# A change to a kernel

A Trainium2 kernel in Tile for eight cores. Each change is traced through the code before it is run; then its result is given, and at the end why.

## The inputs

From the reference program:

~~~python
kernel_name = 'mk_vit_tower_d1_tok_img1024_r4_e381e9'
~~~

The reference program's inputs, by name, type and shape, before any split over the cores:

~~~text
x: bfloat16 [64, 3, 96, 96]
L0_tok_W: bfloat16 [256, 768]
L0_tok_b: bfloat16 [256]
L0_tok_cls_token: bfloat16 [1, 1, 256]
L0_tok_pos_embedding: bfloat16 [1, 37, 256]
L0_attn_Wq: bfloat16 [256, 1024]
L0_attn_bq: bfloat16 [1024]
L0_attn_Wk: bfloat16 [256, 1024]
L0_attn_bk: bfloat16 [1024]
L0_attn_Wv: bfloat16 [256, 1024]
L0_attn_bv: bfloat16 [1024]
L0_attn_Wo: bfloat16 [1024, 256]
L0_attn_bo: bfloat16 [256]
L0_ffn_q_node_w: bfloat16 [15, 256]
L0_ffn_q_node_b: bfloat16 [15]
L0_ffn_q_w1: bfloat16 [16, 256, 64]
L0_ffn_q_b1: bfloat16 [16, 64]
L0_ffn_q_w2: bfloat16 [16, 64, 256]
L0_ffn_q_b2: bfloat16 [16, 256]
L0_ffn_k_node_w: bfloat16 [15, 256]
L0_ffn_k_node_b: bfloat16 [15]
L0_ffn_k_w1: bfloat16 [16, 256, 64]
L0_ffn_k_b1: bfloat16 [16, 64]
L0_ffn_k_w2: bfloat16 [16, 64, 256]
L0_ffn_k_b2: bfloat16 [16, 256]
L0_ffn_v_node_w: bfloat16 [15, 256]
L0_ffn_v_node_b: bfloat16 [15]
L0_ffn_v_w1: bfloat16 [16, 256, 64]
L0_ffn_v_b1: bfloat16 [16, 64]
L0_ffn_v_w2: bfloat16 [16, 64, 256]
L0_ffn_v_b2: bfloat16 [16, 256]
~~~

## The kernel

This version passes the check below.

~~~python
import concourse.bass as bass
import concourse.tile as tile
from concourse import mybir
from concourse.masks import make_identity
from concourse.kernels.custom_comms.mesh import tile_mesh_allgather_device
BF = mybir.dt.bfloat16
F32 = mybir.dt.float32
I32 = mybir.dt.int32
AF = mybir.ActivationFunctionType
OP = mybir.AluOpType
AX = mybir.AxisListType
CORES = ("core_a", "core_b", "hbm")
FFN = ("q", "k", "v")
EPS = 1e-5
MAGIC, K1, K2 = float(0x5F1FFFF9), 2.38924456, 0.703952253
def input_shard_spec():
    return {"x": (CORES, None, None, None)}
def kernel(tc, ins, outs):
    nc = tc.nc
    out = outs[0][:]
    ins = {k: v[:] for k, v in ins.items()}
    vec, act, pe, pool, sp = nc.vector, nc.scalar, nc.tensor, nc.gpsimd, nc.sync
    p = "L0_tok_", "L0_attn_", "L0_ffn_"
    W, Wb, cls, pos = (ins[p[0] + n] for n in ("W", "b", "cls_token", "pos_embedding"))
    A = {n: ins[p[1] + n] for n in ("Wq", "bq", "Wk", "bk", "Wv", "bv", "Wo", "bo")}
    Fi = {f: {n: ins[f"{p[2]}{f}_{n}"] for n in ("node_w", "node_b", "w1", "b1", "w2", "b2")} for f in FFN}
    with tc.sbuf_pool(name="const", bufs=1) as cp, tc.sbuf_pool(name="work", bufs=2) as wp, \
            tc.psum_pool(name="ps", bufs=8) as pp:
        def psum(shape, dt, name):
            return pp.tile(shape, dt, name=name, tag="ps")
        xs = [cp.tile([72, 1536], BF, name=f"xs{h}") for h in range(2)]
        Ws = cp.tile([128, 2, 768], BF, name="Ws")
        rows = cp.tile([18, 128], BF, name="rows")
        posr = cp.tile([39, 256], BF, name="posr")
        zx = cp.tile([128, 512], BF, name="zx")
        ident = cp.tile([128, 128], BF, name="ident")
        vec.memset(zx[:], 0.0)
        dummy = cp.tile([128, 1], F32, name="dummy")
        act.activation(dummy[:], zx[:, 0:1], AF.Exp)
        make_identity(nc, ident[:])
        def xload(h):
            sp.dma_start(out=xs[h][:], in_=ins["x"][4 * h:4 * h + 4].rearrange("b c (hp ph) w -> (b c hp) (ph w)", ph=16))
        xload(0)
        for t in range(2):
            sp.dma_start(out=Ws[:, t], in_=W[128 * t:128 * t + 128, :])
        xload(1)
        act.dma_start(out=posr[0:37, :], in_=pos[0])
        act.dma_start(out=posr[37:38, :], in_=Wb.unsqueeze(0))
        act.dma_start(out=posr[38:39, :], in_=cls[0])
        sel = cp.tile([39, 3, 37], BF, name="sel")
        pool.memset(sel[:], 0.0)
        pool.affine_select(out=sel[:], in_=sel[:], pattern=[[0, 3], [-1, 37]], compare_op=OP.not_equal, fill=1.0, base=0, channel_multiplier=1)
        pool.affine_select(out=sel[:, :, 1:37], in_=sel[:, :, 1:37], pattern=[[0, 3], [0, 36]], compare_op=OP.not_equal, fill=1.0, base=-37, channel_multiplier=1)
        pool.affine_select(out=sel[:, :, 0:1], in_=sel[:, :, 0:1], pattern=[[0, 3], [0, 1]], compare_op=OP.not_equal, fill=1.0, base=-38, channel_multiplier=1)
        ident32 = cp.tile([128, 128], F32, name="ident32")
        pool.tensor_copy(ident32[:], ident[:])
        ones = cp.tile([128, 128], F32, name="ones")
        pool.memset(ones[:], 1.0 / 256.0)
        bc = cp.tile([128, 128], F32, name="bc")
        pool.memset(bc[:], 0.5 * K2 / 32.0)
        gm = cp.tile([128, 4], F32, name="gm")
        pool.memset(gm[:], 0.0)
        for k in range(4):
            pool.memset(gm[32 * k:32 * k + 32, k:k + 1], 1.0)
        H = range(2)
        xT = [cp.tile([128, 3, 8, 37], BF, name=f"xT{f}") for f in H]
        xhi = [cp.tile([128, 2, 8, 37], BF, name=f"xhi{l}") for l in range(2)]
        xlo = [cp.tile([128, 2, 8, 37], BF, name=f"xlo{l}") for l in range(2)]
        k32 = cp.tile([128, 8, 296], F32, name="k32")
        h2 = cp.tile([128, 2, 8, 37], F32, name="h2")
        hidv = [cp.tile([128, 8, 4, 64], BF, name=f"hidv{h}") for h in H]
        q2 = [cp.tile([128, 2, 175], BF, name=f"q2_{h}") for h in H]
        P = [cp.tile([128, 2, 128], BF, name=f"P{h}") for h in H]
        for f in H:
            vec.memset(xT[f][:, :, :, 0:1], 0.0)
        def rowload(q, a, b, src):
            q.dma_start(out=rows[a:b, :], in_=src.rearrange("(t p) -> t p", p=128))
        rowload(sp, 0, 8, A["bq"])
        rowload(sp, 8, 16, A["bk"])
        rowload(sp, 16, 18, A["bo"])
        Wt = {n: cp.tile([128, 2, 1024], BF, name=n) for n in ("Wq", "Wk", "Wv")}
        sp.dma_start(out=Wt["Wv"][:], in_=A["Wv"].rearrange("(c p) n -> p c n", p=128))
        bvb = cp.tile([128, 1024], BF, name="bvb")
        sp.dma_start(out=bvb[:], in_=A["bv"].partition_broadcast(128))
        for n in ("Wq", "Wk"):
            sp.dma_start(out=Wt[n][:], in_=A[n].rearrange("(c p) n -> p c n", p=128))
        nws = cp.tile([45, 256], BF, name="nws")
        nbs = cp.tile([45, 1], BF, name="nbs")
        b1s = cp.tile([128, 3, 8], BF, name="b1s")
        b2x = cp.tile([128, 3, 256], BF, name="b2x")
        M = [cp.tile([128, 3, 4, 64], BF, name=f"M{h}") for h in H]
        dif = cp.tile([128, 15], F32, name="dif")
        mhalf = cp.tile([128, 1], F32, name="mhalf")
        pool.memset(mhalf[:], -0.5)
        Wo = cp.tile([128, 8, 256], BF, name="Wo")
        sp.dma_start(out=Wo[:], in_=A["Wo"].rearrange("(t p) n -> p t n", p=128))
        w1, w2 = {}, {}
        for f in FFN:
            w1[f] = cp.tile([128, 2, 1024], BF, name=f"w1{f}")
            w2[f] = cp.tile([128, 8, 256], BF, name=f"w2{f}")
        def w1load(f):
            for c in range(2):
                sp.dma_start(out=w1[f][:, c, :].rearrange("p (l h) -> p l h", l=16),
                             in_=Fi[f]["w1"][:, c * 128:(c + 1) * 128, :].rearrange("l p h -> p l h"))
        def w2load(f):
            sp.dma_start(out=w2[f][:], in_=Fi[f]["w2"].rearrange("l h o -> (l h) o").rearrange("(p j) o -> p j o", j=8))
        w1load("q")
        WT = cp.tile([128, 6, 256], BF, name="WT")
        rT = cp.tile([128, 18], F32, name="rT")
        hh = cp.tile([128, 2, 8, 37], F32, name="hh")
        def warm(n):
            d = psum([128, 512], F32, "warm")
            for _ in range(n):
                pe.matmul(d[:], lhsT=zx[:, 0:128], rhs=zx[:], start=True, stop=True)
        xp = [[cp.tile([72, 6, 8, 16], BF, name=f"xp{h}{f}", tag=f"xp{h}{f}") for f in H] for h in H]
        def relay(h):
            xv = xs[h][:].rearrange("p (ph w) -> p ph w", w=96)
            for hf in range(2):
                vec.tensor_copy(xp[h][hf][:], xv[:, hf * 8:(hf + 1) * 8, :].rearrange("p a (w b) -> p w a b", w=6))
        def xtrans(h):
            for hf in range(2):
                pt = psum([128, 6, 72], BF, "pt")
                for w in range(6):
                    pe.transpose(pt[:, w, :].rearrange("p (c b q) -> p b c q", c=3, b=4), xp[h][hf][:, w].rearrange("p a b -> p (a b)"), ident[0:72, 0:72])
                dst = xT[hf][:, :, 4 * h:4 * h + 4, 1:37].rearrange("p c b (q w) -> p c b q w", w=6)
                (act.copy if h or hf else vec.tensor_copy)(dst, pt[:].rearrange("p w (c b q) -> p c b q w", c=3, q=6))
        def wtrans(t):
            for k in range(0, 6, 3):
                wps = psum([128, 3, 128], BF, "wps")
                for m in range(3):
                    pe.transpose(wps[:, m, :], Ws[:, t, (k + m) * 128:(k + m + 1) * 128], ident[:])
                (act.copy, vec.tensor_copy)[k // 3](WT[:, k:k + 3, t * 128:(t + 1) * 128], wps[:])
        tiles = [(0, 3), (3, 3), (6, 2)]
        rows_of = [37 * n for _, n in tiles]
        def feat(x, g):
            a, n = tiles[g]
            return x[:, a:a + n, :].rearrange("p i n -> p (i n)")
        def embed(g):
            T = rows_of[g]
            ps = psum([128, 256], F32, "eps")
            for hf in range(2):
                for c in range(3):
                    pe.matmul(ps[0:T], lhsT=feat(xT[hf][:, c], g), rhs=WT[:, 2 * c + hf, :], start=c + hf == 0, stop=False)
            pe.matmul(ps[0:T], lhsT=sel[:].rearrange("p i n -> p (i n)")[:, 0:T], rhs=posr[:], start=False, stop=True)
            return ps
        hs = [wp.tile([128, 256], F32, name=f"hs{g}", bufs=1) for g in range(3)]
        def hsave(g, ps):
            T = rows_of[g]
            act.copy(hs[g][0:T], ps[0:T])
        def ln1(g, ps):
            T = rows_of[g]
            st = wp.tile([128, 6], F32, name="bst")
            mv, v, r = (wp.tile([128, n], F32, name=f"l{n}", tag=f"l{k}") for k, n in enumerate((2, 1, 1)))
            vec.bn_stats(st[0:T], ps[0:T])
            vec.bn_aggr(mv[0:T], st[0:T])
            vec.tensor_scalar(v[0:T], mv[0:T, 1:2], EPS, None, OP.add)
            pool.tensor_tensor(r[0:T], v[0:T], mhalf[0:T], OP.pow)
            return g, ps, mv, r
        def ln1a(g, ps, mv, r):
            T = rows_of[g]
            xh = wp.tile([128, 256], F32, name="xh")
            vec.tensor_scalar(xh[0:T], ps[0:T], mv[0:T, 0:1], r[0:T], OP.subtract, OP.mult)
            return xh
        def trans(g, src, name):
            T = rows_of[g]
            tp = psum([128, 2, 128], F32, name)
            for c in range(2):
                pe.transpose(tp[:, c, 0:T], src[0:T, c * 128:(c + 1) * 128], ident32[0:T, 0:T])
            return tp[:, :, 0:T].rearrange("p c (i n) -> p c i n", n=37)
        def ln1b(g, tv):
            a, n = tiles[g]
            act.copy(xhi[0][:, :, a:a + n, :], tv)
            vec.tensor_tensor(xlo[0][:, :, a:a + n, :], tv, xhi[0][:, :, a:a + n, :], OP.subtract)
        def hcopy(g, tv):
            a, n = tiles[g]
            act.copy(hh[:, :, a:a + n, :], tv)
        def smalls():
            rps = psum([128, 18], BF, "rps")
            pe.transpose(rps[:], rows[:], ident[0:18, 0:18])
            vec.tensor_copy(rT[:], rps[:])
        lnt = {}
        sqs = [cp.tile([128, 2, 4, 37], F32, name=f"sq{h}") for h in H]
        def square(h, t):
            act.activation(sqs[h][:, t], h2[:, t, 4 * h:4 * h + 4], AF.Square)
        def ln2_stats(h):
            src = [h2[:, t, 4 * h:4 * h + 4] for t in range(2)]
            sq = sqs[h]
            st = psum([128, 2, 37], F32, "st")
            for s in range(2):
                for t in range(2):
                    for k in range(4):
                        rhs = sq[:, t, k] if s else src[t][:, k]
                        pe.matmul(st[32 * k:32 * k + 32, s], lhsT=ones[:, 0:32], rhs=rhs, start=t == 0, stop=t == 1, tile_position=(0, 32 * k))
            mb = psum([128, 4, 37], F32, "mb")
            for t in range(2):
                pe.matmul(mb[:], lhsT=ones[:], rhs=src[t], start=t == 0, stop=t == 1)
            m2 = wp.tile([128, 37], F32, name="sm")
            act.activation(m2[:], st[:, 0], AF.Square)
            lnt[h] = src, st, mb, m2
        def ln2_chain(h):
            src, st, mb, m2 = lnt[h]
            v, y, t1 = (wp.tile([128, 37], F32, name=f"s{n}") for n in "vyt")
            yb = wp.tile([128, 4, 37], F32, name="yb")
            R = wp.tile([128, 4, 37], F32, name="R")
            vec.scalar_tensor_tensor(v[:], st[:, 1], EPS, m2[:], OP.add, OP.subtract)
            vec.tensor_scalar(y[:].bitcast(I32), v[:].bitcast(I32), -0.5, MAGIC, OP.mult, OP.add)
            vec.tensor_tensor(t1[:], y[:], y[:], OP.mult)
            vec.tensor_tensor(t1[:], t1[:], v[:], OP.mult)
            vec.scalar_tensor_tensor(y[:], t1[:], K1, y[:], OP.subtract, OP.mult)
            vec.scalar_tensor_tensor(t1[:], y[:], K2 * K2, y[:], OP.mult, OP.mult)
            vec.tensor_tensor(t1[:], t1[:], v[:], OP.mult)
            vec.tensor_tensor(yb[:], y[:].unsqueeze(1).to_broadcast([128, 4, 37]), gm[:].unsqueeze(2).to_broadcast([128, 4, 37]), OP.mult)
            vec.scalar_tensor_tensor(R[:], t1[:].unsqueeze(1).to_broadcast([128, 4, 37]), 3.0, yb[:], OP.subtract, OP.mult)
            return R
        def ln2_center(h):
            src, st, mb, m2 = lnt[h]
            hc = wp.tile([128, 2, 4, 37], F32, name="hc")
            for t in range(2):
                vec.tensor_tensor(hc[:, t], src[t], mb[:], OP.subtract)
            return hc
        def ln2_apply(h, R, hc):
            bps = psum([128, 4, 37], F32, "bps")
            pe.matmul(bps[:], lhsT=bc[:], rhs=R[:], start=True, stop=True)
            d = slice(4 * h, 4 * h + 4)
            for t in range(2):
                vec.tensor_tensor(hc[:, t], hc[:, t], bps[:], OP.mult)
                act.copy(xhi[1][:, t, d], hc[:, t])
            for t in range(2):
                vec.tensor_tensor(xlo[1][:, t, d], hc[:, t], xhi[1][:, t, d], OP.subtract)
        q32 = cp.tile([128, 8, 8, 37], F32, name="q32")
        s32 = [cp.tile([128, 8, 4, 37], F32, name=f"s32_{e}") for e in range(2)]
        def qk():
            for t in range(8):
                for nm in ("Wq", "Wk"):
                    ps = psum([128, 8, 37], F32, "qps")
                    n = 0
                    for c in range(2):
                        for xx in (xhi, xlo):
                            pe.matmul(ps[:], lhsT=Wt[nm][:, c, t * 128:(t + 1) * 128], rhs=xx[0][:, c], start=n == 0, stop=n == 3)
                            n += 1
                    if nm == "Wq":
                        act.activation(q32[:, t], ps[:], AF.Identity, bias=rT[:, t:t + 1])
                    else:
                        vec.tensor_scalar(k32[:, t], ps[:].rearrange("p i n -> p (i n)"), rT[:, 8 + t:9 + t], None, OP.add)
                if t in (3, 5, 7):
                    scores(t - 3)
                if t in (5, 7):
                    attnv(t - 5)
            scores(6)
        def scores(t0):
            ps = [psum([128, 2, 4, 37], F32, f"sps{e}") for e in range(2)]
            for t in range(t0, t0 + 2):
                for pr in range(4):
                    for i in range(2):
                        a = (2 * pr + i) * 37
                        for e in range(2):
                            r = slice(64 * e, 64 * e + 64)
                            pe.matmul(ps[e][64 * i:64 * i + 37, t - t0, pr, :], lhsT=k32[r, t, a:a + 37], rhs=q32[r, t, 2 * pr + i, :], start=True, stop=True)
            for e in range(2):
                act.activation(s32[e][0:37, t0:t0 + 2], ps[e][0:37], AF.Copy, scale=0.125)
                vec.tensor_scalar(s32[e][64:101, t0:t0 + 2], ps[e][64:101], 0.125, None, OP.mult)
        vd = [cp.tile([128, 1024], F32, name=f"vd{g}", tag=f"vd{g}") for g in range(3)]
        v32 = [cp.tile([128, 1024], F32, name=f"v32_{pr}") for pr in range(4)]
        def vproj(g, us=(0, 1)):
            T = rows_of[g]
            for u in us:
                ps = psum([128, 512], F32, "vps")
                n = 0
                for c in range(2):
                    for xx in (xhi, xlo):
                        pe.matmul(ps[0:T], lhsT=feat(xx[0][:, c], g), rhs=Wt["Wv"][:, c, u * 512:(u + 1) * 512], start=n == 0, stop=n == 3)
                        n += 1
                vec.tensor_tensor(vd[g][0:T, u * 512:(u + 1) * 512], ps[0:T], bvb[0:T, u * 512:(u + 1) * 512], OP.add)
        def vmove(g):
            a, n = tiles[g]
            for k in range(n):
                b = a + k
                if k or b % 2:
                    sp.dma_start(out=v32[b // 2][64 * (b % 2):64 * (b % 2) + 37, :], in_=vd[g][37 * k:37 * k + 37, :])
        def values(b):
            for g, (a, n) in enumerate(tiles):
                if a == b and b % 2 == 0:
                    return vd[g][0:37]
            return v32[b // 2][64 * (b % 2):64 * (b % 2) + 37]
        ohi = cp.tile([128, 8, 8, 37], BF, name="ohi")
        olo = cp.tile([128, 8, 8, 37], BF, name="olo")
        def attnv(t0):
            ps = [psum([128, 2, 4, 37], F32, f"ops{i}") for i in range(2)]
            for t in range(t0, t0 + 2):
                for pr in range(4):
                    for i in range(2):
                        for e in range(2):
                            r = slice(64 * i, 64 * i + 37)
                            c0 = (2 * t + e) * 64
                            pe.matmul(ps[i][64 * e:64 * e + 64, t - t0, pr, :], lhsT=values(2 * pr + i)[:, c0:c0 + 64], rhs=s32[e][r, t, pr, :], start=True, stop=True)
            for i in range(2):
                hi, lo = (o[:, t0:t0 + 2].rearrange("p t (pr i) n -> p t pr i n", i=2)[:, :, :, i] for o in (ohi, olo))
                act.copy(hi, ps[i][:])
                vec.tensor_tensor(lo, ps[i][:], hi, OP.subtract)
        wops = {}
        def wo(h, c, ts):
            if ts[0] == 0:
                wops[h, c] = psum([128, 4, 37], F32, "wops")
            ps = wops[h, c]
            for t in ts:
                for o in (ohi, olo):
                    pe.matmul(ps[:], lhsT=Wo[:, t, c * 128:(c + 1) * 128], rhs=o[:, t, 4 * h:4 * h + 4, :], start=t == 0 and o is ohi, stop=t == 7 and o is olo)
            if ts[-1] == 7:
                vec.scalar_tensor_tensor(h2[:, c, 4 * h:4 * h + 4], ps[:], rT[:, 16 + c:17 + c], hh[:, c, 4 * h:4 * h + 4], OP.add, OP.add)
                square(h, c)
        nwT = cp.tile([128, 2, 45], BF, name="nwT")
        nb = cp.tile([45, 1], F32, name="nb")
        b1c = cp.tile([128, 3, 8], F32, name="b1c")
        paths = cp.tile([45, 3, 128], BF, name="paths")
        def node_setup():
            tps = psum([45, 3, 128], BF, "tps")
            for i in range(3):
                pe.transpose(tps[:, i], tt[:, i], ident[:])
            act.copy(paths[:], tps[:])
            nps = psum([128, 2, 46], BF, "nps")
            for c in range(2):
                pe.transpose(nps[:, c, 0:45], nws[:, c * 128:(c + 1) * 128], ident[0:45, 0:45])
            act.copy(nwT[:], nps[:, :, 0:45])
            pool.tensor_scalar(nb[:], nbs[:], -1.0, None, OP.mult)
            pool.tensor_copy(b1c[:], b1s[:])
        def branches(h):
            ps = psum([45, 4, 37], F32, "sp")
            n = 0
            for xx in (xhi, xlo):
                for c in range(2):
                    pe.matmul(ps[:], lhsT=nwT[:, c, :], rhs=xx[1][:, c, 4 * h:4 * h + 4], start=n == 0, stop=n == 3)
                    n += 1
            b = wp.tile([45, 4, 37], BF, name="bits")
            vec.tensor_scalar(b[:], ps[:], nb[:], None, OP.is_ge)
            return b
        def mask(h, i, b):
            ps = psum([128, 4, 37], F32, "mps")
            pe.matmul(ps[:], lhsT=paths[:, i], rhs=b[:], start=True, stop=True)
            vec.tensor_scalar(M[h][:, i, :, 0:37], ps[:], thr[:], None, OP.is_ge)
        k2 = [cp.tile([128, 2, 4, 37], BF, name=f"k2_{h}") for h in H]
        v2 = [cp.tile([128, 256], BF, name=f"v2_{pr}") for pr in range(4)]
        def up(h, i, on_dve=(2, 6), hooks={}):
            f = FFN[i]
            if f == "v":
                hid = hidv[h][:, :, :, 0:37]
            else:
                hid = wp.tile([128, 8, 4, 37], BF, name="hid")[:]
            rl = wp.tile([128, 8, 4, 37], BF, name="rl")
            w1v = w1[f][:].rearrange("p c (q j) -> p c q j", j=8)
            for j in range(8):
                ps = psum([128, 4, 37], F32, "hps")
                for c in range(2):
                    pe.matmul(ps[:], lhsT=w1v[:, c, :, j], rhs=xhi[1][:, c, 4 * h:4 * h + 4], start=c == 0, stop=c == 1)
                if j in on_dve:
                    vec.tensor_scalar(rl[:, j], ps[:], b1c[:, i, j:j + 1], 0.0, OP.add, OP.max)
                else:
                    act.activation(rl[:, j], ps[:], AF.Relu, bias=b1c[:, i, j:j + 1])
                if j in hooks:
                    hooks[j](hid, rl)
            return hid, rl
        def domask(h, i, hr, js=(0, 4)):
            hid, rl = hr
            for j in js:
                m = M[h][:, i, :, 0:37].unsqueeze(1).to_broadcast([128, 4, 4, 37])
                vec.tensor_tensor(hid[:, j:j + 4], rl[:, j:j + 4], m, OP.mult)
        def down(h, i, hr):
            f = FFN[i]
            hid = hr[0]
            for c in range(2):
                ps = psum([128, 4, 37], F32, "ups")
                pe.matmul(ps[:], lhsT=b2x[:, i, c * 128:(c + 1) * 128], rhs=M[h][:, i, :, 0:37], start=True, stop=False)
                for j in range(8):
                    pe.matmul(ps[:], lhsT=w2[f][:, j, c * 128:(c + 1) * 128], rhs=hid[:, j], start=False, stop=j == 7)
                act.copy(q2[h][:, c, 0:148] if f == "q" else k2[h][:, c].rearrange("p i n -> p (i n)"), ps[:].rearrange("p i n -> p (i n)"))
        def downv(h, q, hook=None):
            s2 = slice(2 * q, 2 * q + 2)
            ps = psum([128, 256], F32, "u2ps")
            pe.matmul(ps[:], lhsT=M[h][:, 2, s2, :].rearrange("p i n -> p (i n)"), rhs=b2x[:, 2, :], start=True, stop=False)
            for j in range(8):
                pe.matmul(ps[:], lhsT=hidv[h][:, j, s2, :].rearrange("p i n -> p (i n)"), rhs=w2["v"][:, j, :], start=False, stop=j == 7)
                if j == 4 and hook:
                    hook()
            (act.copy if q == 0 else vec.tensor_copy)(v2[2 * h + q][:], ps[:])
        def softmax(h):
            ps = psum([128, 2, 37], F32, "s2ps")
            for q in range(2):
                for i in range(2):
                    a = (2 * q + i) * 37
                    for c in range(2):
                        pe.matmul(ps[64 * i:64 * i + 64, q, :], lhsT=q2[h][:, c, a:a + 64], rhs=k2[h][:, c, 2 * q + i, :], start=c == 0, stop=c == 1)
            mx = wp.tile([128, 2], F32, name="mx")
            vec.tensor_reduce(mx[:], ps[:], AX.X, OP.max)
            sh = wp.tile([128, 2, 37], F32, name="sh", bufs=1)
            vec.tensor_tensor(sh[:], ps[:], mx[:].unsqueeze(2).to_broadcast([128, 2, 37]), OP.subtract)
            E = es2[h] = wp.tile([128, 2, 37], F32, name="E")
            act.activation(E[:], sh[:], AF.Exp, scale=1.0 / 16.0)
        es2, ris = {}, {}
        def softsum(h):
            ri = ris[h] = wp.tile([128, 2], F32, name="ri")
            vec.tensor_reduce(ri[:], es2[h][:], AX.X, OP.add)
            vec.reciprocal(ri[:], ri[:])
        def softnorm(h):
            for i in range(2):
                r = slice(64 * i, 64 * i + 64)
                vec.tensor_tensor(P[h][r, :, 64 * i:64 * i + 37], es2[h][r], ris[h][r].unsqueeze(2).to_broadcast([64, 2, 37]), OP.mult)
        def ptrans(h):
            PT = wp.tile([128, 2, 2, 37], BF, name="PT")
            tp = psum([128, 2, 2, 64], BF, "ptp")
            for q in range(2):
                pe.transpose(tp[:, q].rearrange("p i n -> p (i n)"), P[h][:, q, :], ident[:])
            vec.tensor_copy(PT[:], tp[:, :, :, 0:37])
            return PT
        ov = out.rearrange("(r hf pr i) n d -> hf pr (i n) r d", r=8, hf=2, pr=2)
        late = [cp.tile([37, 8, 256], BF, name=f"late{i}") for i in range(2)]
        every = {}
        hres = cp.tile([74, 2, 256], F32, name="hres")
        def h2trans():
            tp = psum([74, 2, 256], F32, "tp")
            for q in range(2):
                for c in range(2):
                    pe.transpose(tp[:, q, c * 128:(c + 1) * 128], h2[:, c, 2 * q:2 * q + 2, :].rearrange("p i n -> p (i n)"), ident32[:])
            return tp
        ops = {}
        def residual(h, q):
            op = ops[h, q] = psum([74, 256], F32, "fps")
            a = 4 * h + 2 * q
            for c in range(2):
                pe.matmul(op[:, c * 128:(c + 1) * 128], lhsT=h2[:, c, a:a + 2, :].rearrange("p i n -> p (i n)"), rhs=ident32[:], start=c == 0, stop=False)
        mines = {(h, q): cp.tile([74, 256], BF, name=f"mine{h}{q}") for h in H for q in range(2)}
        def final(h, PT, q):
            op = ops[h, q] if h else psum([74, 256], F32, "fps")
            pe.matmul(op[:], lhsT=PT[:, q].rearrange("p i n -> p (i n)"), rhs=v2[2 * h + q][:], start=not h, stop=True)
            if not h:
                vec.tensor_tensor(mines[h, q][:], op[:], hres[:, q], OP.add)
            else:
                (act.copy, vec.tensor_copy)[q](mines[h, q][:], op[:])
        def last(cc):
            for i in range(2):
                inc = cc.remote_dma_broadcast_einops(late[i][:], mines[1, 1][37 * i:37 * i + 37, :], remote_sem=cc.sems[3 + i], repeat="R P F -> S P R F")
                cc.wait_inc(cc.sems[3 + i], inc, acquire=[late[i][:]])
                sp.dma_start(out=ov[1, 1][37 * i:37 * i + 37], in_=late[i][:])
        def send(cc, h, q):
            inc = cc.remote_dma_broadcast_einops(every[h, q][:], mines[h, q][:], remote_sem=cc.sems[2 * h + q], repeat="R P F -> S P R F")
            cc.wait_inc(cc.sems[2 * h + q], inc, acquire=[every[h, q][:]])
            sp.dma_start(out=ov[h, q], in_=every[h, q][:])
        with tc.manual_schedule(engines={mybir.EngineType.PE, mybir.EngineType.DVE, mybir.EngineType.Activation, mybir.EngineType.Pool, mybir.EngineType.SP}):
            warm(5)
            relay(0)
            xtrans(0)
            wtrans(0)
            wtrans(1)
            relay(1)
            es = [embed(0)]
            ln = [ln1(0, es[0])]
            xtrans(1)
            xh = [ln1a(*ln[0])]
            hsave(0, es[0])
            es.append(embed(1))
            xt = [trans(0, xh[0], "xtp")]
            ln.append(ln1(1, es[1]))
            ln1b(0, xt[0])
            es.append(embed(2))
            xh.append(ln1a(*ln[1]))
            hsave(1, es[1])
            vproj(0, (0,))
            xt.append(trans(1, xh[1], "xtp"))
            ln.append(ln1(2, es[2]))
            ln1b(1, xt[1])
            vproj(0, (1,))
            xh.append(ln1a(*ln[2]))
            hsave(2, es[2])
            w2load("q")
            vmove(0)
            w1load("k")
            xt.append(trans(2, xh[2], "xtp"))
            ln1b(2, xt[2])
            vproj(1)
            vmove(1)
            w2load("k")
            vproj(2)
            vmove(2)
            w1load("v")
            w2load("v")
            for g in range(3):
                hcopy(g, trans(g, hs[g], "htp"))
            smalls()
            pool.memset(b2x[:], 0.0)
            for d in range(4):
                n = 2 ** d
                pool.iota(dif[:, n - 1:2 * n - 1], [[-128, n]], base=0, channel_multiplier=n, allow_small_or_imprecise_dtypes=True)
            ge = [cp.tile([128, 15], F32, name=f"ge{k}") for k in range(3)]
            tt = cp.tile([128, 3, 45], BF, name="tt")
            thr = cp.tile([128, 1], F32, name="thr")
            pool.memset(tt[:], 0.0)
            for k, lim in enumerate((0.0, 64.0, 128.0)):
                pool.tensor_scalar(ge[k][:], dif[:], lim, None, OP.is_ge)
            pool.tensor_tensor(ge[0][:], ge[0][:], ge[2][:], OP.add)
            pool.tensor_scalar(ge[1][:], ge[1][:], 2.0, None, OP.mult)
            for i in range(3):
                pool.tensor_tensor(tt[:, i, 15 * i:15 * i + 15], ge[1][:], ge[0][:], OP.subtract)
            pool.tensor_scalar(ge[2][:], tt[:, 0, 0:15], 0.0, None, OP.max)
            for h in H:
                pool.memset(q2[h][:, :, 148:175], 0.0)
                pool.memset(P[h][:], 0.0)
                pool.memset(M[h][:], 0.0)
                for j in range(8):
                    pool.memset(hidv[h][:, j, :, 37:64], 0.0)
            vec.tensor_reduce(thr[:], ge[2][:], AX.X, OP.add)
            for i, f in enumerate(FFN):
                sp.dma_start(out=nws[15 * i:15 * i + 15, :], in_=Fi[f]["node_w"])
                sp.dma_start(out=nbs[15 * i:15 * i + 15, :], in_=Fi[f]["node_b"].unsqueeze(1))
                sp.dma_start(out=b1s[:, i, :], in_=Fi[f]["b1"].rearrange("l h -> (l h)").rearrange("(p j) -> p j", j=8))
                sp.dma_start(out=b2x[0:128:8, i, :], in_=Fi[f]["b2"])
        with tc.manual_schedule(engines={mybir.EngineType.PE, mybir.EngineType.DVE, mybir.EngineType.Activation}):
            qk()
            three = (0, 0), (0, 1), (1, 0)
            for hc in three:
                wo(*hc, (0, 1))
            attnv(4)
            for hc in three:
                wo(*hc, (2, 3))
            attnv(6)
            for hc in three:
                wo(*hc, (4, 5))
            node_setup()
            for hc in three:
                wo(*hc, (6, 7))
            wo(1, 1, range(4))
            ln2_stats(0)
            RA = [ln2_chain(0)]
            wo(1, 1, range(4, 8))
            RA.append(ln2_center(0))
            tp = h2trans()
            ln2_apply(0, *RA)
            ln2_stats(1)
            act.copy(hres[:], tp[:])
        bA = branches(0)
        hq = up(0, 0, ())
        for i in range(3):
            mask(0, i, bA)
        RB = ln2_chain(1), ln2_center(1)
        domask(0, 0, hq)
        hk = up(0, 1, (4,))
        down(0, 0, hq)
        domask(0, 1, hk)
        hv = up(0, 2)
        ln2_apply(1, *RB)
        down(0, 1, hk)
        domask(0, 2, hv)
        bB = branches(1)
        hq = up(1, 0)
        softmax(0)
        for i in range(3):
            mask(1, i, bB)
        softsum(0)
        domask(1, 0, hq)
        softnorm(0)
        for k, key in enumerate(((0, 0), (0, 1), (1, 0))):
            every[key] = cp.tile([74, 8, 256], BF, name=f"every{k}", tag=f"vd{k}")
        with tc.collective(replica_groups=[list(range(8))], shared_outs=[e[:] for e in (*every.values(), *late)], sems=5) as cc, \
                tc.manual_schedule(engines={mybir.EngineType.PE, mybir.EngineType.DVE, mybir.EngineType.Activation}):
            hk = up(1, 1)
            downv(0, 0)
            domask(1, 1, hk)
            downv(0, 1)
            PT = ptrans(0)
            down(1, 0, hq)
            for q in range(2):
                final(0, PT, q)
                send(cc, 0, q)
            down(1, 1, hk)
            def upper(hid, rl):
                softnorm(1)
                domask(1, 2, (hid, rl), (0,))
            hv = up(1, 2, (2, 5), {1: lambda hid, rl: softmax(1), 4: lambda hid, rl: softsum(1), 6: upper})
            domask(1, 2, hv, (4,))
            residual(1, 0)
            residual(1, 1)
            downv(1, 0)
            PT = ptrans(1)
            def early():
                final(1, PT, 0)
                send(cc, 1, 0)
            for c in range(2):
                d = slice(128 * c, 128 * c + 128)
                ps = psum([128, 128], F32, "u3ps")
                pe.matmul(ps[:], lhsT=M[1][:, 2, 2:4, :].rearrange("p i n -> p (i n)"), rhs=b2x[:, 2, d], start=True, stop=False)
                for j in range(8):
                    pe.matmul(ps[:], lhsT=hidv[1][:, j, 2:4, :].rearrange("p i n -> p (i n)"), rhs=w2["v"][:, j, d], start=False, stop=j == 7)
                (act.copy, vec.tensor_copy)[c](v2[3][:, d], ps[:])
                if c == 0:
                    early()
            op = ops[1, 1]
            for c in range(2):
                d = slice(128 * c, 128 * c + 128)
                pe.matmul(op[:, d], lhsT=PT[:, 1].rearrange("p i n -> p (i n)"), rhs=v2[3][:, d], start=False, stop=c == 1)
            vec.tensor_copy(mines[1, 1][:], op[:])
            last(cc)
~~~

## The check

Each version is built for the chip and then run in the instruction-level simulator with its race detector on. The run must end, and the outputs must be finite and agree with the reference within bounds. A version can fail by a data race, a semaphore race, a deadlock, NaN or inf, wrong values, a read of memory that it has not written, or a refusal by the build. The simulator fills memory that was never written with NaN and refuses most reads of bytes that still belong to an earlier tile. Tile gives a tile its slot at its first write; tiles of one tag take their slots in the order in which the code first writes them, while other ready work may be reordered; a deadlock over slots is found when the kernel is built.

## Change 1, to the kernel above

~~~diff
--- before.py
+++ after.py
@@ -256,9 +256,8 @@
                         for e in range(2):
                             r = slice(64 * e, 64 * e + 64)
                             pe.matmul(ps[e][64 * i:64 * i + 37, t - t0, pr, :], lhsT=k32[r, t, a:a + 37], rhs=q32[r, t, 2 * pr + i, :], start=True, stop=True)
-            for e in range(2):
-                act.activation(s32[e][0:37, t0:t0 + 2], ps[e][0:37], AF.Copy, scale=0.125)
-                vec.tensor_scalar(s32[e][64:101, t0:t0 + 2], ps[e][64:101], 0.125, None, OP.mult)
+            act.activation(s32[0][0:101, t0:t0 + 2], ps[0][0:101], AF.Copy, scale=0.125)
+            vec.tensor_scalar(s32[1][0:101, t0:t0 + 2], ps[1][0:101], 0.125, None, OP.mult)
         vd = [cp.tile([128, 1024], F32, name=f"vd{g}", tag=f"vd{g}") for g in range(3)]
         v32 = [cp.tile([128, 1024], F32, name=f"v32_{pr}") for pr in range(4)]
         def vproj(g, us=(0, 1)):
@@ -462,19 +461,20 @@
             es.append(embed(2))
             xh.append(ln1a(*ln[1]))
             hsave(1, es[1])
+            ln.append(ln1(2, es[2]))
             vproj(0, (0,))
             xt.append(trans(1, xh[1], "xtp"))
-            ln.append(ln1(2, es[2]))
             ln1b(1, xt[1])
+            xh.append(ln1a(*ln[2]))
             vproj(0, (1,))
-            xh.append(ln1a(*ln[2]))
             hsave(2, es[2])
             w2load("q")
             vmove(0)
             w1load("k")
+            vproj(1, (0,))
             xt.append(trans(2, xh[2], "xtp"))
             ln1b(2, xt[2])
-            vproj(1)
+            vproj(1, (1,))
             vmove(1)
             w2load("k")
             vproj(2)
@@ -525,10 +525,9 @@
             node_setup()
             for hc in three:
                 wo(*hc, (6, 7))
-            wo(1, 1, range(4))
             ln2_stats(0)
             RA = [ln2_chain(0)]
-            wo(1, 1, range(4, 8))
+            wo(1, 1, range(8))
             RA.append(ln2_center(0))
             tp = h2trans()
             ln2_apply(0, *RA)
~~~

### Trace

1. Hunks in order.
 - `scores`: four evacuations (rows 0:37 and 64:101 of each `ps[e]`) become two. ACT reads `ps[0][0:101]` into `s32[0]`, and DVE reads `ps[1][0:101]` into `s32[1]`.
 - Prologue: `ln1(2, es[2])` moves ahead of `vproj(0, (0,))`, `ln1a(*ln[2])` moves ahead of `vproj(0, (1,))`, and `vproj(1)` splits around `trans(2, ...)` and `ln1b(2, ...)`. Tags touched include `ps`, `bst`, `l0..l2` and `xh`.
 - `wo(1, 1, ...)`: both halves merge into `wo(1, 1, range(8))` after `ln2_chain(0)`. This touches tag `ps`, `h2` and `sqs[1]`.
 - No semaphore, pool or tile shape changes.

2. Scores, writers. The only writes to these tiles are `pe.matmul(ps[e][64 * i:64 * i + 37, t - t0, pr, :], lhsT=k32[r, t, a:a + 37], ...)`.
 - First call `scores(0)`, t=0, pr=0, i=0: a=0, 37 stationary columns, so output rows 0..36. With i=1: a=37, output rows 64..100.
 - Middle, t=1, pr=2, i=1: a=185, rows 64..100 again.
 - Last, t=1, pr=3, i=1: a=259, rows 64..100.
 - The free range 2*4*37 = 296 fp32 (1184 bytes) is fully covered, but only on rows 0..36 and 64..100. Rows 37..63 are never an output row.

3. Scores, readers. `ps[0][0:101]` spans rows 0..100, which includes the 27 rows 37..63 over all 296 columns. `ps[1][0:101]` does the same. Could anything else have filled those rows for this tile? `psum(...)` gives a fresh tile with `tag="ps"` on every call, and nothing memsets it, so no.

4. What lies in those rows? The pool is `bufs=8` on one tag, and dozens of tiles precede this one. Before `scores(0)` at t=3, `qk` alone makes 4*2 = 8 `qps` tiles of [128, 8, 37], each 1184 bytes on all 128 partitions. The slot therefore holds bytes of an earlier tile in rows 37..63. Do the matmuls take over the rest of the quadrant? The Trainium skill's PSUM page says a matmul sets the written bits of its columns across the whole 32-partition quadrant, while data on the inactive partitions stays untouched. Rows 37..63 keep the earlier tile's data whatever the bits say. The simulator refuses such a read.

5. Would the values matter? `attnv` reads `s32[e][r, t, pr, :]` with `r = slice(64 * i, 64 * i + 37)`, so rows 37..63 of `s32` are never consumed. Wrong values would not arise from them. The fault is the read itself. Elsewhere the code covers whole-tile reads with full writes: `softmax` writes 64 rows per image through `q2[h][:, c, a:a + 64]` with columns 148:175 memset, and then reads `ps[:]`.

6. Scores, legality and bank sharing. Partitions 0..100 from start 0 are one dim-0 range. The output is fp32 SBUF and the input is one PSUM tensor. ACT and DVE now touch different tiles, hence different banks, so no collision is added.

7. Prologue slots. Does the third `l0` or `bst` tile wait on something later? Each has two slots. `ln[0]`'s `mv` and `r` were last read by `ln1a(*ln[0])`, well before the moved `ln1(2, ...)`. The third `xh` needs `xh[0]` free, and its last reader is `trans(0, xh[0], ...)`, also earlier. These close without a cycle.

8. Prologue data. `vproj(1, (0,))` reads `xhi[0]` and `xlo[0]` for images 3..5, written by `ln1b(1, xt[1])` higher up. `vmove(1)` still follows `vproj(1, (1,))`, so both halves of `vd[1]` exist. `es[2]` is live until `hsave(2, es[2])`. The open `ps` tiles stay a few out of eight.

9. `wo(1, 1, range(8))`: `ts[0] == 0` allocates and `ts[-1] == 7` finishes, with start on t=0 `ohi` and stop on t=7 `olo`. `ln2_stats(0)` needs `h2` images 0..3 and `sqs[0]`, produced by `wo(0, 0, ...)` and `wo(0, 1, ...)`, both done in the preceding loop. `st`, `mb` and `wops` are three live slots. `ln2_stats(1)` still comes after `square(1, 1)`. No fault appears here.

10. Weighing. The two reorderings trace clean. The widened evacuation reads 27 rows that no matmul of that tile writes, on every schedule and at the first `scores(0)`, ahead of any use of the result. The expected failure is a refused read of stale PSUM bytes. NaN is a lesser alternative, since the slots have held other tiles.

Verdict before the run: it reads memory that it has not written, or goes out of bounds (chance of passing: 6 in 100).

### Result

The version read memory that it had not written, or went out of bounds.

~~~text
concourse.bass_interp.WorkerFailure: Worker process crashed during simulation: 1 (exit code 1), 2 (exit code 1), 3 (exit code 1), 4 (exit code 1), 5 (exit code 1), 6 (exit code 1), 7 (exit code 1), 8 (exit code 1)
Worker 1 raised RuntimeError: Attempt to read data for psum tensor sps0_540 (id: 34) accessed memory that's potentially conflicting with
- qps_492 (line 30, id: 26)
(The other workers' errors are in this exception's `raised`, and on stderr.)
~~~

## Trying a fix

Steps 2 to 4 found it: `sps0_540` (id 34) is a `ps[0]` tile, and `qps_492` (line 30, id 26) is the earlier tile whose bytes remain in its rows 37..63. Image 0 of each pair must write 64 rows; `ps[1]` has the same gap.

~~~diff
--- before.py
+++ after.py
@@ -256,5 +256,5 @@
                         for e in range(2):
                             r = slice(64 * e, 64 * e + 64)
-                            pe.matmul(ps[e][64 * i:64 * i + 37, t - t0, pr, :], lhsT=k32[r, t, a:a + 37], rhs=q32[r, t, 2 * pr + i, :], start=True, stop=True)
+                            pe.matmul(ps[e][64 * i:64 + 37 * i, t - t0, pr, :], lhsT=k32[r, t, a:a + 64 - 27 * i], rhs=q32[r, t, 2 * pr + i, :], start=True, stop=True)
             act.activation(s32[0][0:101, t0:t0 + 2], ps[0][0:101], AF.Copy, scale=0.125)
             vec.tensor_scalar(s32[1][0:101, t0:t0 + 2], ps[1][0:101], 0.125, None, OP.mult)
~~~

For `i=0` the output becomes rows 0..63, for `i=1` it stays 64..100, so both tiles are written over 0..100. The largest `i=0` slice of `k32` ends at 222 + 64 = 286, within 296 written columns; for `i=1` it ends at 296. The extra rows hold finite scores that `attnv` never reads. No tile is added. The remaining risk is a fault in the moved prologue or `wo` lines, which trace clean. Chance of passing: 93 in 100.

The patched version passed the check.

The run confirms that writing rows 0..63 for the first image of each pair ends the refused read, and that nothing else in the version fails the check; the patched version was not run on a chip. The patch cures the fault: every row read is now written by that tile's matmuls. It keeps both merged evacuations, the reordered prologue and the merged `wo`, adds no wait or tile to the code, and computes 27 extra score rows, never used, per first image. No hunk was tested alone.

## Why change 1 failed

The deciding rule comes from the message and the stated check: most reads of bytes that still belong to an earlier tile are refused, these two evacuations' reads included, whether or not anything later uses them. Before the change these lines were safe because the evacuations read only `ps[e][0:37]` and `ps[e][64:101]`, the rows that the matmuls write.

On a chip the extra rows would likely do no harm (not run): the PSUM page says inactive partitions keep their data, each lane's copy stays in its partition, and `attnv` takes only `slice(64 * i, 64 * i + 37)`. The old `qps` readers feed `k32` and `q32`, which these matmuls need.

The trace in hindsight. Steps 2 to 4 decided it. Recounted: 27 rows, 296 columns, 1184 bytes and 4*2 = 8 `qps` tiles before `scores(0)` all hold. Step 5's "never consumed" holds too: `attnv` slices 37 rows from 0 or 64. The result settles the doubt of step 10 between a refused read and NaN: the read was refused. The patched version keeps both reorderings and the merged `wo(1, 1, range(8))` and passes, so the conclusions of steps 7 to 9 agree with the simulator's run.

To carry over. When separate evacuations of a PSUM tile are merged into one wider partition range, list the rows of every write into that tile, matmul or other, and check that they cover the whole range read, even where later code ignores the gap.
